# A change to a kernel

A Trainium2 kernel in raw Bass. Each change is traced through the code before it is run; then its result is given, and at the end why.

## The inputs

From the reference program:

~~~python
kernel_name = 'mk_decoder_postln_d2_seqx_r8_3e023a'
~~~

The reference program's inputs, by name, type and shape:

~~~text
x: float32 [4, 512, 128]
ctx_1024: float32 [4, 77, 128]
L0_attn_ln_gamma: float32 [128]
L0_attn_ln_beta: float32 [128]
L0_attn_Wq: float32 [128, 1024]
L0_attn_Wk: float32 [128, 1024]
L0_attn_Wv: float32 [128, 1024]
L0_attn_Wo: float32 [1024, 128]
L0_xattn_Wq: float32 [128, 1024]
L0_xattn_bq: float32 [1024]
L0_xattn_Wk: float32 [128, 1024]
L0_xattn_bk: float32 [1024]
L0_xattn_Wv: float32 [128, 1024]
L0_xattn_bv: float32 [1024]
L0_xattn_Wo: float32 [1024, 128]
L0_xattn_bo: float32 [128]
L0_xattn_ln_gamma: float32 [128]
L0_xattn_ln_beta: float32 [128]
L0_ffn_router_w: float32 [8, 128]
L0_ffn_w1: float32 [8, 512, 128]
L0_ffn_b1: float32 [8, 512]
L0_ffn_w2: float32 [8, 128, 512]
L0_ffn_b2: float32 [8, 128]
L1_attn_Wq: float32 [128, 1024]
L1_attn_Wk: float32 [128, 1024]
L1_attn_Wv: float32 [128, 1024]
L1_attn_Wg: float32 [128, 1024]
L1_attn_Wa: float32 [128, 16]
L1_attn_ba: float32 [16]
L1_attn_Wo: float32 [1024, 128]
L1_attn_gn_w: float32 [1024]
L1_attn_gn_b: float32 [1024]
L1_xattn_Wq: float32 [128, 512]
L1_xattn_Wk: float32 [128, 512]
L1_xattn_Wv: float32 [128, 512]
L1_xattn_Wo: float32 [512, 128]
L1_xattn_bo: float32 [128]
L1_ffn_Wr: float32 [128, 8]
L1_ffn_br: float32 [8]
L1_ffn_W1: float32 [8, 128, 256]
L1_ffn_b1: float32 [8, 256]
L1_ffn_W2: float32 [8, 256, 128]
L1_ffn_b2: float32 [8, 128]
~~~

## The kernel

This version passes the check below. Parts that the changes do not touch are left out, as marked.

~~~python
from contextlib import ExitStack
import concourse.bass as bass
from concourse import mybir
P = 128
ALU = mybir.AluOpType
ACT = mybir.ActivationFunctionType
AX = mybir.AxisListType.X
F32 = mybir.dt.float32
BF16 = mybir.dt.bfloat16
U32 = mybir.dt.uint32
F32R = mybir.dt.float32r
NB = 4
S = 512
NT = S // P
D = 128
DH = 64
C = 77
# ... lines 18 to 25 left out
PB, PC, PD, PE_, PF = 4, 8, 12, 16, 20
# ... lines 27 to 41 left out
    _n += _w
NCOLS = _n
ROWS = {"xg": (0, 128), "xb": (128, 256), "ba": (256, 272), "br": (272, 280)}
# ... lines 45 to 52 stand in the diff
        def sb(name, shape, dt=F32):
            return ctx.enter_context(nc.sbuf_tensor(name, shape, dt))
        sems = {}
        def sem(name):
            if name not in sems:
                sems[name] = ctx.enter_context(nc.semaphore(name))
            return sems[name]
        bank = [ctx.enter_context(nc.psum_tensor(f"bank{i}", [P, S], F32)) for i in range(8)]
        x_ext = sb("x_ext", [P, NB * NT, XW])
        x_all = x_ext[:, :, 0:D]
        xT_all = sb("xT_all", [P, NB, S])
        yT = sb("yT", [P, S])
        res = sb("res", [P, NT, D])
        OT = sb("OT", [P, NPAIR, S])
        with nc.sbuf_tensor("W0_low", [P, 8192], F32R) as W0_low:
            pass
        W0 = sb("W0", [P, 8192])
        with nc.sbuf_tensor("W1_low", [P, 5120], F32R) as W1_low:
            pass
        W1 = sb("W1", [P, 5120])
# ... lines 73 to 80 stand in the diff
        bn2 = sb("bn2", [P, 2 * NT, 6])
        mv2 = sb("mv2", [P, 2 * NT, 2])
        ln2 = sb("ln2", [P, 2, 4, 2 * NT])
        mv = sb("mv", [P, NT, 2])
        lnv = sb("lnv", [P, 6, NT])
        rt = sb("rt", [P, 12, 4, 8])
        ri = sb("ri", [P, 4, 8], U32)
        work = sb("work", [P, WORK])
        gat = sb("gat", [P, 16 * XW])
        xb = gat[:, 0:NT * D]
        oh = sb("oh", [P, NB * NT * 2 * E])
        rk = sb("rk", [P, NB * NT * 2])
        ef = sb("ef", [P, NB * NT * 2])
        wk = sb("wk", [P, NB * NT * 2])
        s1 = sb("s1", [P, NB * NT * 2], U32)
        run = sb("run", [P, (NB * NT + 1) * E])
        msum = sb("msum", [P, NT * E])
        am = sb("am", [P, NT * E])
        tm = sb("tm", [P, NT * 2 * E])
        em = sb("em", [P, TILES0], mybir.dt.int32)
        xr = sb("xr", [P, TILES0], mybir.dt.int32)
        ctu = sb("ctu", [P, E], U32)
        HALF = (slice(0, DH), slice(DH, P))
        def col(name, i=0):
            return cols[:, COLS[name][0] + i:COLS[name][0] + i + 1]
        def const(name, src=cst, start=0):
            a, b = CONSTS[name]
            return src[:, a - start:b - start]
        ident = const("ident")
        upto = const("upto")
        after = const("after")
# ... lines 112 to 132 left out
        masks_in = work[:, end_a + 8:end_a + 8 + NCONSTS - NKEPT]
# ... lines 134 to 151 left out
        elD, a = carve(a, S, 3)
        dmD, a = carve(a, 2 * S, 2)
# ... lines 154 to 169 left out
        lsel_b = [lselD[:, i * 256:(i + 1) * 256].bitcast(BF16) for i in range(2)]
        def v3(ap, n):
            return ap.rearrange("p (n k) -> p n k", n=n)
        wqA, wkA, wvA, woA = (W0[:, i * 1024:(i + 1) * 1024] for i in range(4))
        wqB, wkB, wvB, woB = (W1[:, i * 1024:(i + 1) * 1024] for i in range(4))
        woD = W1[:, 4096:5120]
        wD_high = W0_low[:, 4096:8192]
# ... lines 177 to 182 stand in the diff
            return {0: woA, 1: woB, 3: woD, 4: woE}[ph]
        def o_slot(w, p):
# ... lines 185 to 188 left out
        CROSS = {1: dict(n="B", w0=PB, np=NPAIR, wq=wqB, wk=wkB, wv=wvB, bias=True),
                 4: dict(n="E", w0=PE_, np=HX1 // 2, wq=wqE, wk=wkE, wv=wvE, bias=False)}
        MOE = {2: dict(n="C", w0=PC, ft=FT0, k=2, tiles=TILES0, j0=0, b0=0, r=0, func=ACT.Gelu, w1=0, w2=4096, free="B_s"),
# ... lines 192 to 213 left out
        x_ready, xTp_ready, xT_ready = sem("x_ready"), sem("xTp_ready"), sem("xT_ready")
# ... lines 215 to 217 left out
        consts_ready = sem("consts_ready")
# ... lines 219 to 251 left out
        def take(pe, i, reader, value):
            if i in owner:
                s, n = owner[i]
                pe.wait_ge(s, n)
            owner[i] = (reader, value)
            return bank[i]
# ... lines 258 to 265 left out
        def _(sp):
            sp.dma_start(x_all[:, 0:4, :], T["x"][0].rearrange("(t p) d -> p t d", p=P)).then_inc(dma_in["x0"], 16)
            for i, n in ((0, "L0_attn_Wq"), (2, "L0_attn_Wv")):
                sp.dma_start(W0[:, i * 1024:(i + 1) * 1024], T[n]).then_inc(dma_in["A"], 16)
# ... lines 270 to 279 left out
            for i in range(BLANKS):
                sp.wait_ge(sem("zeroed"), i + 2)
                for ph in (2, 5):
                    blank = T[f"xs{ph}"].rearrange("(n p) d -> p n d", p=P)
                    n = min(16, XS_ROWS // P - 16 * i)
                    sp.dma_start(blank[:, 16 * i:16 * i + n, :], v3(gat[:, 0:n * XW], n)).then_inc(dma_in["zero"], 16)
# ... lines 286 to 320 left out
            sp.dma_start(second(MOE[2]), T["v2"]).then_inc(dma_in["wC"], 16)
# ... lines 322 to 331 left out
            sp.dma_start(second(MOE[5]), T["v5"]).then_inc(dma_in["wF"], 16)
            moe_tiles(MOE[5], 5)
            moe_back(MOE[5])
            for b in range(NB):
                if b % 2:
                    sp.wait_ge(sem("F_x"), b // 2 + 1)
                else:
                    sp.wait_ge(x_ready, PF + b // 2 + 1)
# ... lines 340 to 343 left out
        def _(pe):
            mm = nc.tensor.matmul
# ... lines 346 to 367 left out
            def turn_x(w):
                pe.wait_ge(x_ready, w + 1)
# ... lines 370 to 386 left out
            def a_qk(g, w, ready, done):
# ... lines 388 to 390 left out
                mm(out[:, :], w[:, p * P:(p + 1) * P], xnT[b % 2], start=True, stop=True).then_inc(sem(ready), 1)
            def a_scores(u):
# ... lines 393 to 396 left out
                out = [take(pe, (u + hh) % 3, sem("a_e"), u + hh + 1) for hh in range(2)]
# ... lines 398 to 401 left out
            def a_turn(u):
                pe.wait_ge(sem("a_n"), u + 1)
                out = take(pe, 3 + u % 2, sem("a_pt"), u + 1)
# ... lines 405 to 407 left out
            def a_out(g, k):
                b, p = g // 8, g % 8
                if k == 0:
                    pe.wait_ge(sem("a_pt"), 8 * g + 8)
                    pe.wait_ge(sem("a_vs"), 8 * b + 4 * (p // 4) + 4)
                    take(pe, 5, sem("a_o"), g + 1)
# ... lines 414 to 472 left out
            def cross_scores(c, b, t):
# ... lines 474 to 479 left out
                for p in range(np_):
                    if p % 3 == 0:
                        out = take(pe, p // 3, sem(n + "_sub"), u + 1)
# ... lines 483 to 486 left out
            def cross_turn(c, b, t):
# ... lines 488 to 491 left out
                for q in range(nq):
                    k = nq * u + q
                    out = take(pe, 3 + k % 2, sem(n + "_pt"), k + 1)
# ... lines 495 to 546 left out
            def moe_prefix(m_, b):
# ... lines 548 to 552 left out
                mm(out[:, n:2 * n], after, msum[:, :], start=False, stop=True).then_inc(sem("M_pre"), 1)
            def moe_turn(m_, j):
# ... lines 555 to 557 left out
                nc.tensor.transpose(out[:, 0:P], xgM[J % NX][:, 0:D], ident).then_inc(sem("M_xtp"), 1)
            chosen = {}
            def moe_h(m_, j):
                J = m_["j0"] + j
                pe.wait_ge(sem("M_xT"), J + 1)
                out = take(pe, J % 3, sem("M_h"), J + 1)
# ... lines 564 to 566 left out
            def moe_y(m_, j):
                J, ft = m_["j0"] + j, m_["ft"]
                pe.wait_ge(sem("M_h"), J + 1)
                out = take(pe, 3 + J % 2, sem("M_y"), J + 1)
# ... lines 571 to 595 left out
            def d_alpha(b):
                pe.wait_ge(xT_ready, PC + b + 1)
                out = take_next(pe, ("d_al", b), sem("d_z"), b + 1)
                for t in range(NT):
                    m = mm(out[:, t * H:(t + 1) * H], xT_all[:, b, t * P:(t + 1) * P], rw[:, 16:32], start=True, stop=True)
                m.then_inc(sem("d_al"), 1)
            def d_sums(b):
                pe.wait_ge(sem("d_sp"), b + 1)
                out = take_next(pe, ("d_LT", b), sem("d_LTr"), b + 1)
                for t in range(NT):
                    m = mm(out[0:H, t * P:(t + 1) * P], v3(spD[3], NT)[:, t, :], upto, start=True, stop=True)
                m.then_inc(sem("d_LT"), 1)
                out = take_next(pe, ("d_lc", b), sem("d_lcs"), b + 1)
                mm(out[:, 0:64], upto, spD[3], start=True, stop=True)
                mm(out[:, 64:128], after, spD[3], start=True, stop=True).then_inc(sem("d_lcp"), 1)
            def d_split_wait(b, which, half):
                pe.wait_ge(sem("d_xs"), b + 1)
                if b == 0:
                    pe.wait_ge(sem("d_ws"), D_SPLITS.index((which, half)) + 1)
            def d_v(b, hf, t):
                n = 8 * b + 4 * hf + t
                d_split_wait(b, V_, hf)
                out = take_next(pe, ("d_v", n), sem("d_vs"), n + 1)
                r, at = slice(t * P, (t + 1) * P), V_ * 1024 + hf * S
# ... lines 620 to 640 stand in the diff
                d_split_wait(b, which, p // 4)
                reader = (sem("d_silu"), 2 * g + i + 1) if i < 2 else (sem("d_th"), g + 1)
                out = take_next(pe, ("d_p", g, i), *reader)
                r = slice(which * 1024 + p * P, which * 1024 + (p + 1) * P)
                mm(out[:, :], wD_high[:, r], xh_D[b % 2], start=True, stop=False)
                mm(out[:, :], W1_low[:, r], xh_D[b % 2], start=False, stop=False)
                mm(out[:, :], wD_high[:, r], xl_D[b % 2], start=False, stop=True)\
                    .then_inc(sem("d_gp_" if i == 2 else "d_pp"), 1)
            def d_scores(g):
                pe.wait_ge(sem("d_silu"), 2 * g + 2)
                out = [take(pe, 2 + hh, sem("d_at"), 2 * g + hh + 1) for hh in range(2)]
                for c in range(NT):
                    r = slice(c * P, (c + 1) * P)
                    for hh in range(2):
                        m = mm(out[hh][:, r], kTD[g % 2][HALF[hh], r], qTD[g % 2][HALF[hh], r], start=True, stop=True)
                m.then_inc(sem("d_s"), 1)
            def d_kturn(g):
                out = take(pe, 4, sem("d_kd"), g + 1)
                for c in range(NT):
                    m = nc.tensor.transpose(out[:, c * P:(c + 1) * P], kTD[g % 2][:, c * P:(c + 1) * P], ident)
                m.then_inc(sem("d_kt"), 1)
            def d_state(g):
# ... lines 663 to 665 left out
                out = take(pe, 4, sem("d_st"), g + 1)
                for c in range(NT - 1):
                    m = mm(out[:, c * P:(c + 1) * P], kdD[g % 2][:, c * P:(c + 1) * P],
                           v3(vD[p // 4], NT)[:, c, (p % 4) * P:(p % 4 + 1) * P], start=True, stop=True)
                m.then_inc(sem("d_dl"), 1)
            def d_out(g):
# ... lines 672 to 674 left out
                out = take(pe, 5, sem("d_o"), g + 1)
                for c in range(1, NT):
                    mm(out[:, c * P:(c + 1) * P], stD[g % 2][:, (c - 1) * P:c * P], qeD[g % 3][:, c * P:(c + 1) * P],
                       start=(c == 1), stop=False, skip_group_check=True)
                pe.wait_ge(sem("d_at"), 2 * g + 2)
                for c in range(NT):
                    for hh in range(2):
                        at = hh * S + c * P
                        m = mm(out[hh * DH:(hh + 1) * DH, c * P:(c + 1) * P],
                               v3(vD[p // 4], NT)[:, c, (p % 4) * P + hh * DH:(p % 4) * P + (hh + 1) * DH],
                               atD[g % 3][:, at:at + P], start=False, stop=True, skip_group_check=True)
                m.then_inc(sem("d_pv"), 1)
            def d_mean(k, i):
# ... lines 688 to 690 left out
                mm(out[:, 0:4], block, src, start=True, stop=True).then_inc(sem("d_gp"), 1)
            def phase_d():
# ... lines 693 to 704 stand in the diff
                    b, s = g // 8, g % 8
                    if 1 <= g <= 32:
                        d_state(g - 1)
# ... lines 708 to 714 stand in the diff
                    if g + 1 < 32:
                        d_decay_to(g + 1, 1)
# ... lines 717 to 723 left out
                        d_mean((g - 6) // 4, 0)
                    if s in (3, 7) and g >= 7:
# ... lines 726 to 732 stand in the diff
                            tail(PD + b - 1, s)
                        if s in (2, 3):
# ... lines 735 to 743 stand in the diff
                                d_v(b + 1, 0, 2 * s - 11)
            cross(1)
# ... lines 746 to 750 left out
        def _(act):
            A = nc.scalar.activation
# ... lines 753 to 757 left out
            def tail(w, s):
                ph, b = w // NB, w % NB
                at = tail_steps(w)
                if s == at[0] + out_pieces(w) - 1:
# ... lines 762 to 765 left out
                    if ph in (1, 4):
                        A(yT[:, :], src[:, :], ACT.Identity, bias=col("bo0" if ph == 1 else "bo1")).then_inc(yT_ready, 1)
                    else:
                        A(yT[:, :], src[:, :], ACT.Copy).then_inc(yT_ready, 1)
                if s == at[4]:
                    keep_xT(w)
            def keep_xT(w):
                act.wait_ge(xTp_ready, w + 1)
                A(xT_all[:, w % NB, :], where["xT", w][:, :], ACT.Copy).then_inc(xT_ready, 1)
# ... lines 775 to 781 left out
            def a_v(b, hf, t):
# ... lines 783 to 786 left out
                A(v3(vA[hf], NT)[:, t, :], where["a_v", n][:, :], ACT.Copy).then_inc(sem("a_vs"), 1)
            def a_evac(g, proj, dst, done, scale):
# ... lines 789 to 791 left out
                A(dst[g % 2], where[proj, g][:, :], ACT.Copy, scale=scale).then_inc(sem(done), 1)
# ... lines 793 to 809 left out
            def a_o(g):
# ... lines 811 to 813 left out
                A(OT[:, g % 8, :], bank[5][:, :], ACT.Copy).then_inc(sem("a_o"), 1)
            act.dma_start(cst[:, :], T["consts"][:, 0:NKEPT]).then_inc(dma_in["small"], 16)
            act.dma_start(cols[:, :], T["cols"]).then_inc(dma_in["small"], 16)
            act.dma_start(W0[:, 1024:2048], T["L0_attn_Wk"]).then_inc(dma_in["A"], 16)
            act.dma_start(masks_in, T["consts"][:, NKEPT:NCONSTS]).then_inc(dma_in["masks"], 16)
            loaded(act, "small", DMA_COUNT["small"])
            a_norm_T(0)
            act.wait_ge(consts_ready, 1)
# ... lines 822 to 871 left out
            def cross_exp(c, b, t):
# ... lines 873 to 877 left out
                A(p, p, ACT.Exp, scale=0.125).then_inc(sem(n + "_e"), 1)
# ... lines 879 to 890 left out
            def cross_pt(c, b, t):
# ... lines 892 to 894 left out
                if t == 0 and b:
                    act.wait_ge(sem(n + "_pv"), c["np"] * b)
# ... lines 897 to 926 left out
            def moe_exp(m_, b):
                n = m_["n"]
                act.wait_ge(sem("M_d"), m_["b0"] + b + 1)
                if n == "C":
                    A(lnv[:, 4, :], lnv[:, 3, :], ACT.Exp).then_inc(sem("M_e"), 1)
                else:
                    A(rt[:, 2, :, :], rt[:, 1, :, :], ACT.Exp).then_inc(sem("M_e"), 1)
            def moe(ph):
# ... lines 935 to 941 left out
                for j in range(m_["tiles"]):
# ... lines 943 to 946 left out
                    for f in range(ft):
                        at = ft * P + f
                        i = A(hTM[J % 3][:, f * P:(f + 1) * P], bank[J % 3][:, f * P:(f + 1) * P], m_["func"],
                              bias=slot(m_, J)[:, at:at + 1])
                    i.then_inc(sem("M_h"), 1)
                if ph == 5:
                    for b in (1, 3):
                        act.wait_ge(sem("F_st"), b // 2 + 1)
                        for t in range(NT):
                            x = x_all[:, 4 * b + t, :]
                            i = A(x, x, ACT.Identity, scale=ln2[:, b // 2, 1, NT + t:NT + t + 1],
                                  bias=ln2[:, b // 2, 3, NT + t:NT + t + 1])
                        i.then_inc(sem("F_x"), 1)
            def d_softplus(b):
                act.wait_ge(sem("d_az"), b + 1)
                link(A(spD[2], spD[1], ACT.Exp, scale=-1.0))
                A(spD[2], spD[2], ACT.Ln, bias=1.0).then_inc(sem("d_ln"), 1)
            def d_kdec(b):
# ... lines 965 to 967 left out
                A(kdecD[b % 2], lcD[b % 2][:, 64:128], ACT.Exp, scale=-1.0).then_inc(sem("d_kdec"), 1)
            def d_v(b, hf, t):
                n = 8 * b + 4 * hf + t
                act.wait_ge(sem("d_vp"), n + 1)
                if b and t == 0:
                    act.wait_ge(sem("d_pv"), 8 * b - 8 + 4 * hf + 4)
# ... lines 974 to 993 stand in the diff
                src = where["d_p", g, i][:, :]
                if i < 2:
# ... lines 996 to 998 left out
                    A(tqD[i], src, ACT.Tanh, scale=0.5).then_inc(sem("d_tq"), 1)
                else:
# ... lines 1001 to 1003 left out
                    A(thD[g % 8], src, ACT.Tanh, scale=0.5).then_inc(sem("d_th"), 1)
            def d_o(g):
# ... lines 1006 to 1009 left out
                elif g == 0:
                    act.wait_ge(y_ready, PB + 4)
                A(o_slot(PD + g // 8, g % 8), bank[5][:, :], ACT.Copy).then_inc(sem("d_o"), 1)
            def d_affine(k):
# ... lines 1014 to 1016 left out
                for i in range(4):
                    o = o_slot(PD + b, p0 + i)
                    A(o, o, ACT.Identity, scale=gateD[k % 2][:, i:i + 1], bias=gateD[k % 2][:, 4 + i:5 + i])\
                        .then_inc(sem("d_on"), 1)
            def phase_d():
# ... lines 1022 to 1024 left out
                for t in range(NT):
                    d_v(0, 0, t)
# ... lines 1027 to 1029 left out
                d_decays(0)
                for g in range(32 + 4):
                    b, s = g // 8, g % 8
                    if g + 1 < 32:
                        d_tanh(g + 1, 0)
                        d_tanh(g + 1, 1)
                        d_decays(g + 1)
                    if 1 <= g <= 32:
                        d_tanh(g - 1, 2)
                    if 2 <= g < 34:
                        d_o(g - 2)
                    if s in (0, 4) and g >= 8:
# ... lines 1042 to 1048 stand in the diff
                            tail(PD + b - 1, s)
                        if s in (2, 3):
# ... lines 1051 to 1059 stand in the diff
                                d_v(b + 1, 0, 2 * s - 11)
                d_affine(7)
            cross(1)
# ... lines 1063 to 1067 left out
        def _(dve):
# ... lines 1069 to 1074 left out
            def ln_stats(src):
                for t in range(NT):
                    i = V.bn_stats(bn[:, t, :], src[:, t, :])
                link(i)
                for t in range(NT):
                    i = V.bn_aggr(mv[:, t, :], bn[:, t, :])
                link(i)
                link(V.tensor_scalar(lnv[:, 0, :], mv[:, :, 1], EPS, None, ALU.add))
# ... lines 1083 to 1088 left out
            def ln_rstd():
                rsqrt(lnv[:, 0, :], lnv[:, 2, :], lnv[:, 1, :])
            def ln_apply(src, dst, rstd=True):
                if rstd:
                    ln_rstd()
                for t in range(NT):
                    i = V.tensor_scalar(dst[:, t, :], src[:, t, :], mv[:, t, 0:1], lnv[:, 1, t:t + 1],
                                        ALU.subtract, ALU.mult)
                return i
            def tail(w, s):
# ... lines 1099 to 1101 left out
                if s == at[1]:
                    dve.wait_ge(yt_ready, yn(w) + 1)
                    V.tensor_tensor(res[:, :, :], x, v3(where["yt", w][:, :], NT), ALU.add).then_inc(sem("sum_done"), 1)
# ... lines 1105 to 1107 left out
                if spread_norm(w):
# ... lines 1109 to 1113 left out
                    if s == at[2]:
                        ln_apply(res, x, rstd=False).then_inc(x_ready, 1)
                elif ph == 1:
# ... lines 1117 to 1128 left out
                    if s == at[3]:
                        dve.wait_ge(sem("B_sum2"), b + 1)
                        ln_stats(res)
                        ln_apply(res, x).then_inc(x_ready, 1)
                elif s == at[2]:
                    ln_apply(res, x).then_inc(x_ready, 1)
# ... lines 1135 to 1141 left out
            def a_max(u):
# ... lines 1143 to 1145 left out
                V.tensor_reduce(nmax[:, u % 8:u % 8 + 1], bank[u % 3][:, :], AX, ALU.max, negate=True)\
# ... lines 1147 to 1153 left out
            loaded(dve, "x0")
            ln_stats(x_all[:, 0:4, :])
            ln_apply(x_all[:, 0:4, :], v3(xn, NT)).then_inc(sem("a_xn"), 1)
# ... lines 1157 to 1165 stand in the diff
                if u >= 1:
                    a_norm(u - 1)
                if u < NU:
                    a_max(u)
                if u < NU:
# ... lines 1171 to 1174 left out
                    if b + 1 < NB and s == 23:
                        ln_stats(x_all[:, 4 * b + 4:4 * b + 8, :])
                    if b + 1 < NB and s == 24:
                        ln_rstd()
                    if b + 1 < NB and s == 25:
                        dve.wait_ge(sem("a_xnp"), b + 1)
                        ln_apply(x_all[:, 4 * b + 4:4 * b + 8, :], v3(xn, NT), rstd=False).then_inc(sem("a_xn"), 1)
            def cross_k(c):
# ... lines 1183 to 1185 left out
                for p in range(c["np"]):
                    dve.wait_ge(sem(n + "_kp"), p + 1)
                    src = where[n + "k", p]
                    for hh in range(2):
                        r = slice(hh * DH, (hh + 1) * DH)
# ... lines 1191 to 1320 left out
            def moe_map(m_):
# ... lines 1322 to 1339 left out
                V.tensor_tensor(xr[:, 0:n], row[:, 0:n], const("tile")[:, 0:n], ALU.add).then_inc(sem("M_xi"), 1)
            def moe(ph):
# ... lines 1342 to 1371 left out
                if ph == 2:
                    close_x(m_, 0)
# ... lines 1374 to 1376 left out
            def close_two(m_, b):
                x = x_all[:, 4 * b:4 * b + 8, :]
                dve.wait_ge(x_ready, m_["w0"])
# ... lines 1380 to 1397 left out
                dve.wait_ge(sem("F_st"), b // 2 + 1)
                for t in range(NT):
# ... lines 1400 to 1405 stand in the diff
                dve.wait_ge(sem(f"M_g{b}"), 32 + 16 * (m_["b0"] // NB))
                for k in range(m_["k"]):
                    for t in range(NT):
                        i = V.scalar_tensor_tensor(out=res[:, t, :], in0=gathered(m_, b, t, k), scalar=w[:, t, k:k + 1],
                                                   in1=(res if k else x)[:, t, :], op0=ALU.mult, op1=ALU.add)
                    if k == m_["k"] - 1:
                        i.then_inc(sem("M_cb"), 1)
# ... lines 1413 to 1420 stand in the diff
                    dve.wait_ge(sem("d_gp_"), 8 * (b - 1))
                split_to(xh_D[b % 2], xl_D[b % 2], xT_all[:, b, :]).then_inc(sem("d_xs"), 1)
            def d_split_w(i):
                which, half = D_SPLITS[i]
                r = slice(which * 1024 + half * S, which * 1024 + (half + 1) * S)
                split_to(wD_high[:, r], W1_low[:, r], W1[:, r]).then_inc(sem("d_ws"), 1)
            def d_z(b):
                dve.wait_ge(sem("d_al"), b + 1)
                ba = rows[:, ROWS["ba"][0]:ROWS["ba"][1]].unsqueeze(1).to_broadcast([P, NT, H])
# ... lines 1430 to 1433 left out
            def d_sp(b):
                dve.wait_ge(sem("d_ln"), b + 1)
                V.scalar_tensor_tensor(out=spD[3], in0=spD[0], scalar=0.0, in1=spD[2], op0=ALU.max, op1=ALU.add)\
                    .then_inc(sem("d_sp"), 1)
            def d_lsel(b):
                dve.wait_ge(sem("d_LT"), b + 1)
                split_rows(where["d_LT", b][0:H, :], H, lsel_b[b % 2], ("d_LTr", b + 1)).then_inc(sem("d_lsel"), 1)
# ... lines 1441 to 1454 left out
            def d_kd(g):
# ... lines 1456 to 1460 left out
                kdec = v3(kdecD[b % 2], NT)[:, :, 2 * p:2 * p + 2].unsqueeze(3).to_broadcast([P, NT, 2, DH])
                V.tensor_tensor(kdD[g % 2].rearrange("p (c h d) -> p c h d", c=NT, h=2),
                                bank[4][:, :].rearrange("p (c h d) -> p c h d", c=NT, h=2), kdec, ALU.mult)\
                    .then_inc(sem("d_kd"), 1)
            def d_at(g):
                dve.wait_ge(sem("d_s"), g + 1)
# ... lines 1467 to 1473 stand in the diff
            def d_st(g):
                dve.wait_ge(sem("d_dl"), g + 1)
                dve.wait_ge(sem("d_el"), g + 1)
                if g >= 2:
                    dve.wait_ge(sem("d_pv"), g - 1)
                st, el = v3(stD[g % 2], NT - 1), elD[g % 3]
                own = block.unsqueeze(1).to_broadcast([P, NT - 1, P])
                link(V.scalar_tensor_tensor(out=st, in0=v3(bank[4][:, 0:3 * P], NT - 1), scalar=0.25 * DH, in1=own,
# ... lines 1482 to 1488 left out
            def d_stats(g):
                dve.wait_ge(sem("d_pv"), g + 1)
                V.bn_stats(gn6[:, 0:6], bank[5][:, :]).then_inc(sem("d_bs"), 1)
# ... lines 1492 to 1531 left out
            def phase_d():
# ... lines 1533 to 1539 left out
                d_sp(0)
                d_split_w(2)
                d_lsel(0)
                d_silu(0, 0)
                d_silu(0, 1)
                for g in range(32 + 4):
# ... lines 1546 to 1548 left out
                    if g + 1 < 32:
                        d_silu(g + 1, 0)
                        d_silu(g + 1, 1)
# ... lines 1552 to 1558 stand in the diff
                    if 2 <= g < 34:
                        d_stats(g - 2)
# ... lines 1561 to 1563 left out
                        d_var((g - 7) // 4)
                    if s in (1, 5) and g >= 9:
# ... lines 1566 to 1581 stand in the diff
                d_gated(7, (0, 1, 2, 3))
            cross(1)
            moe(2)
# ... lines 1585 to 1588 left out
        def _(pool):
            G = nc.gpsimd
# ... lines 1591 to 1595 left out
            link(G.memset(gat[:, :], 0.0))
            loaded(pool, "small", DMA_COUNT["small"])
            def blank(i):
                G.tensor_scalar(v3(gat[:, 0:16 * XW], 16)[:, :, D + 1], const("slot")[:, 0:16],
                                float(2 * NB * S + 2048 * i), None, ALU.add).then_inc(sem("zeroed"), 1)
            blank(0)
            G.memset(run[:, 0:E], 0.0).then_inc(sem("zeroed"), 1)
            for u in range(NB * UNITS):
                if u % 16 == 15 and u // 16 + 1 < BLANKS:
                    loaded(pool, "zero", 2 * (u // 16 + 1))
                    blank(u // 16 + 1)
                pool.wait_ge(sem("a_r"), u + 1)
                G.tensor_tensor(pA[u % 5], pA[u % 5], rsum[1][:, u % 8:u % 8 + 1].to_broadcast([P, S]), ALU.mult)\
                    .then_inc(sem("a_n"), 1)
            def tail(w, s):
                b = w % NB
                if w // NB == 1 and s == tail_steps(w)[0]:
                    pool.wait_ge(x_ready, b + 1)
# ... lines 1614 to 1617 left out
                    G.tensor_tensor(v3(xb, NT), x_all[:, 4 * b:4 * b + 4, :], shift, ALU.add).then_inc(sem("B_xb"), 1)
            def cross(ph):
# ... lines 1620 to 1628 left out
                G.memset(kd[DH:P, 0:c["np"], :, 0, :], 0.0).then_inc(sem(n + "_zero"), 1)
                if ph == 1:
                    enter(pool, ph)
                G.memset(vcB[DH:P, :], 0.0).then_inc(sem(n + "_zero"), 1)
# ... lines 1633 to 1637 left out
                for u in range(NB * NT + 3):
                    if 1 <= u < NB * NT + 1:
# ... lines 1640 to 1642 left out
                        G.tensor_tensor(p, p, statB[3 + i][:, 0:hs].unsqueeze(2).to_broadcast([P, hs, C]), ALU.mult)\
                            .then_inc(sem(n + "_n"), 1)
                    cross_tail(tail, c["w0"], u)
                    if u == 15:
                        moe_scatter(MOE[ph + 1], 0)
            def moe_scatter(m_, b):
                pool.wait_ge(sem("M_idx"), m_["b0"] + b + 1)
                if m_["b0"] + b == 0:
                    loaded(pool, "zero", DMA_COUNT["zero"])
                for t in range(NT):
                    for k in range(m_["k"]):
                        G.indirect_dma_start(T["xs2" if m_["n"] == "C" else "xs5"],
                                             bass.IndirectOffsetOnAxis(s1[:, pair(m_, b, t, k)], 0),
                                             x_ext[:, 4 * b + t, :], None).then_inc(sem("M_sc"), 16)
            def moe(ph):
                m_ = MOE[ph]
# ... lines 1659 to 1663 left out
                for j in range(m_["tiles"]):
                    J = m_["j0"] + j
                    pool.wait_ge(sem("M_y"), J + 1)
                    G.indirect_dma_start(T["yt"], bass.IndirectOffsetOnAxis(idM[J % NY], 0), yM[J % NY], None)\
                        .then_inc(sem(f"M_ys{J % NY}"), 16)
# ... lines 1669 to 1675 stand in the diff
                        pool.wait_ge(sem("d_pv"), g - 2)
                    G.tensor_tensor(qeD[g % 3], qTD[g % 2], elD[g % 3], ALU.mult).then_inc(sem("d_qe"), 1)
# ... lines 1678 to 1682 left out
def kernel(**inputs):
    import numpy as np
    import concourse.bacc as bacc
    from concourse.bass_utils import run_bass_kernel_spmd
    I = {k: np.asarray(v) for k, v in inputs.items()}
# ... lines 1688 to 1695 left out
    def expert(w1, w2, b1, b2, ft):
# ... lines 1697 to 1699 left out
        w = np.concatenate([a, c, np.broadcast_to(b2, (P, E, D))], axis=2)
        return np.pad(w, ((0, 0), (0, (XS_ROWS // P - 1) // (CAP // P) + 1 - E), (0, 0))), b
# ... lines 1702 to 1704 left out
    arrays["cols"] = np.concatenate([by_partition(I[k], n) for k, n in (
        ("L0_attn_ln_gamma", 1), ("L0_attn_ln_beta", 1), ("L0_xattn_bq", 8), ("L0_xattn_bk", 8), ("L0_xattn_bv", 8),
        ("L0_xattn_bo", 1), ("L1_attn_gn_w", 8), ("L1_attn_gn_b", 8), ("L1_xattn_bo", 1))], axis=1)
    arrays["rows"] = np.concatenate([I["L0_xattn_ln_gamma"], I["L0_xattn_ln_beta"], I["L1_attn_ba"], I["L1_ffn_br"]])
    arrays["narrow"] = np.concatenate([I["L0_ffn_router_w"].T, I["L1_ffn_Wr"], I["L1_attn_Wa"]], axis=1)
    i = np.arange(P)
    c = np.zeros((P, NCONSTS), np.float32)
    c[:, 0:128] = np.eye(P)
    c[:, 128:256] = i[:, None] <= i[None, :]
    c[:, 256:384] = i[:, None] > i[None, :]
    c[:, 384:512] = (i[:, None] // DH == i[None, :] // DH) * (1.0 / DH)
    c[:, 512:520] = np.arange(E)
    c[:, 520:584] = (np.arange(E)[None, :] <= np.arange(E)[:, None]).reshape(1, E * E)
    c[:, 584:584 + TILES0] = np.arange(TILES0)
# ... lines 1719 to 1725 stand in the diff
    feed = {}
    for k, a in arrays.items():
        a = np.ascontiguousarray(a)
# ... lines 1729 to 1737 left out
~~~

## The check

Each version is built for the chip and then run in the instruction-level simulator with its race detector on. The run must end, and the outputs must be finite and agree with the reference within bounds. A version can fail by a data race, a semaphore race, a deadlock, NaN or inf, wrong values, a read of memory that it has not written, or a refusal by the build. The simulator fills memory that was never written with NaN and refuses most reads of bytes that still belong to an earlier tile. The race detector takes semaphore waits and drains, with what follows from them, as order. Queue order serves between TensorE's matmuls and transposes, except in the row-tile case below; on another engine it does not order a compute instruction's write after an earlier compute instruction's read, whatever the distance. It also counts as data races, when nothing orders them, two engines on one PSUM bank and 32-partition quadrant, reads included; two matmuls from different row tiles of one tiling mode into one bank and quadrant; and two Pool instructions in which different Q7 cores both read or both write the same 16 partitions, the cores being counted from each operand's start partition. A wait on an engine's compute instruction covers its earlier compute instructions. Most reads of SBUF or PSUM bytes last written under another tensor's name are refused, padding included.

## Change 1, to the kernel above

~~~diff
--- before.py
+++ after.py
@@ -45,8 +45,8 @@
 NROWS = 280
 CONSTS = {"ident": (0, 128), "upto": (128, 256), "after": (256, 384), "block": (384, 512), "iota": (512, 520),
           "tri": (520, 584), "tile": (584, 584 + TILES0), "slot": (584 + TILES0, 584 + 2 * TILES0),
-          "sel": (662, 678), "mask": (678, 1190)}
-NCONSTS = 1190
+          "sel": (662, 678)}
+NCONSTS = 678
 NKEPT = 662
 def decoder(nc, T):
     with ExitStack() as ctx:
@@ -73,8 +73,6 @@
         cols = sb("cols", [P, NCOLS])
         rows = sb("rows", [P, NROWS])
         cst = sb("cst", [P, NKEPT])
-        mask = sb("mask", [P, S], BF16)
-        ident_b = sb("ident_b", [P, P], BF16)
         sel = sb("sel", [P, H], BF16)
         rw = sb("rw", [P, 32])
         bn = sb("bn", [P, NT, 6])
@@ -177,6 +175,7 @@
         xh_D, xl_D = ([W0_low[:, 2048 + (2 * i + j) * S:2048 + (2 * i + j + 1) * S] for j in range(2)] for i in range(2))
         Q, K, V_, GATE = range(4)
         D_SPLITS = [(V_, 0), (Q, 0), (K, 0), (GATE, 0), (V_, 1), (Q, 1), (K, 1), (GATE, 1)]
+        SPLITS_AT = {0: (3,), 1: (4,), 2: (5, 6), 3: (7,)}
         wqE, wkE, wvE, woE = (W0[:, i * 512:(i + 1) * 512] for i in range(4))
         ctxT = sb("ctxT", [P, NB * C])
         def out_w(ph):
@@ -620,21 +619,13 @@
                 mm(out[:, :], xh_D[b % 2][:, r], wD_high[:, at:at + S], start=True, stop=False)
                 mm(out[:, :], xl_D[b % 2][:, r], wD_high[:, at:at + S], start=False, stop=False)
                 mm(out[:, :], xh_D[b % 2][:, r], W1_low[:, at:at + S], start=False, stop=True).then_inc(sem("d_vp"), 1)
-            def d_decays(g):
-                b, p = g // 8, g % 8
-                if p == 0:
-                    pe.wait_ge(sem("d_lsel"), b + 1)
-                out = take(pe, 0, sem("d_el"), g + 1)
-                for hh in range(2):
-                    m = mm(out[hh * DH:(hh + 1) * DH, :], sel[:, 2 * p + hh:2 * p + hh + 1].to_broadcast([P, DH]),
-                           lsel_b[b % 2], start=True, stop=True)
-                m.then_inc(sem("d_lp"), 1)
             def d_decay_to(g, hh):
                 b, p = g // 8, g % 8
-                out = take(pe, 1 - hh, sem("d_dm"), 2 * g + hh + 1)
+                if p == 0 and hh == 0:
+                    pe.wait_ge(sem("d_lsel"), b + 1)
+                out = take(pe, hh, sem("d_dm"), 2 * g + hh + 1)
                 mm(out[:, :], sel[:, 2 * p + hh:2 * p + hh + 1].to_broadcast([P, P]), lsel_b[b % 2],
-                   start=True, stop=False)
-                mm(out[:, :], ident_b[:, :], mask[:, :], start=False, stop=True).then_inc(sem("d_la"), 1)
+                   start=True, stop=True).then_inc(sem("d_la"), 1)
             def d_proj(g, i):
                 b, p = g // 8, g % 8
                 which = (Q, K, GATE)[i]
@@ -693,12 +684,13 @@
                 loaded(pe, "D", DMA_COUNT["D"])
                 turn_x(PC)
                 d_alpha(0)
-                for t in range(NT):
+                for t in (0, 1):
                     d_v(0, 0, t)
                 d_sums(0)
+                for t in (2, 3):
+                    d_v(0, 0, t)
                 d_proj(0, 0)
                 d_proj(0, 1)
-                d_decays(0)
                 d_decay_to(0, 0)
                 d_decay_to(0, 1)
                 for g in range(32 + 4):
@@ -708,7 +700,6 @@
                     if g + 1 < 32:
                         d_proj(g + 1, 0)
                         d_proj(g + 1, 1)
-                        d_decays(g + 1)
                         d_decay_to(g + 1, 0)
                     if g < 32:
                         d_scores(g)
@@ -726,7 +717,7 @@
                         d_mean((g - 7) // 4, 1)
                     if g >= 16:
                         tail(PD + b - 2, s + 8)
-                    if g in (1, 5, 9):
+                    if g in (3, 7, 11):
                         turn_x(PC + g // 4 + 1)
                     if g < 32:
                         if b:
@@ -735,9 +726,9 @@
                             d_v(b, 1, 2 * s - 4)
                             d_v(b, 1, 2 * s - 3)
                         if b + 1 < NB:
-                            if s == 2:
+                            if s == 4:
                                 d_alpha(b + 1)
-                            if s == 4:
+                            if s == 5:
                                 d_sums(b + 1)
                             if s in (6, 7):
                                 d_v(b + 1, 0, 2 * s - 12)
@@ -974,20 +965,21 @@
                 A(v3(vD[hf], NT)[:, t, :], where["d_v", n][:, :], ACT.Copy).then_inc(sem("d_vs"), 1)
             def d_decays(g):
                 b, p = g // 8, g % 8
-                act.wait_ge(sem("d_lp"), g + 1)
                 if g >= 3:
                     act.wait_ge(sem("d_st"), g - 2)
                     act.wait_ge(sem("d_qe"), g - 2)
-                A(elD[g % 3], bank[0][:, :], ACT.Exp, scale=-1.0).then_inc(sem("d_el"), 1)
                 if p == 0:
                     act.wait_ge(sem("d_lcs"), b + 1)
                 if g >= 2:
                     act.wait_ge(sem("d_at"), 2 * (g - 1))
                 for hh in range(2):
                     act.wait_ge(sem("d_la"), 2 * g + hh + 1)
+                    i = A(elD[g % 3][HALF[hh], :], bank[hh][HALF[hh], :], ACT.Exp, scale=-1.0)
+                    if hh:
+                        i.then_inc(sem("d_el"), 1)
                     for c in range(NT):
                         k = c * H + 2 * p + hh
-                        i = A(dmD[g % 2][:, (NT * hh + c) * P:(NT * hh + c + 1) * P], bank[1 - hh][:, c * P:(c + 1) * P],
+                        i = A(dmD[g % 2][:, (NT * hh + c) * P:(NT * hh + c + 1) * P], bank[hh][:, c * P:(c + 1) * P],
                               ACT.Exp, scale=-1.0, bias=lcD[b % 2][:, k:k + 1])
                     i.then_inc(sem("d_dm"), 1)
             def d_tanh(g, i):
@@ -1042,7 +1034,7 @@
                         d_affine((g - 8) // 4)
                     if g >= 16:
                         tail(PD + b - 2, s + 8)
-                    if g in (1, 5, 9):
+                    if g in (3, 7, 11):
                         keep_xT(PC + g // 4 + 1)
                     if g < 32:
                         if b:
@@ -1051,9 +1043,9 @@
                             d_v(b, 1, 2 * s - 4)
                             d_v(b, 1, 2 * s - 3)
                         if b + 1 < NB:
-                            if s == 2:
+                            if s == 4:
                                 d_softplus(b + 1)
-                            if s == 4:
+                            if s == 5:
                                 d_kdec(b + 1)
                             if s in (6, 7):
                                 d_v(b + 1, 0, 2 * s - 12)
@@ -1157,9 +1149,7 @@
             loaded(dve, "small", DMA_COUNT["small"])
             loaded(dve, "masks")
             V.tensor_scalar(x_ext[:, :, D + 1], const("slot")[:, 0:NB * NT], 2.0, None, ALU.mult)
-            V.tensor_copy(ident_b[:, :], ident)
-            V.tensor_copy(sel[:, :], const("sel", masks_in, NKEPT))
-            V.tensor_copy(mask[:, :], const("mask", masks_in, NKEPT)).then_inc(consts_ready, 1)
+            V.tensor_copy(sel[:, :], const("sel", masks_in, NKEPT)).then_inc(consts_ready, 1)
             NU = NB * UNITS
             for u in range(NU + 1):
                 b, s, g, j = u // UNITS, u % UNITS, u // 8, u % 8
@@ -1400,6 +1390,18 @@
                     j = V.tensor_scalar(x[:, t, :], x[:, t, :], y[:, t:t + 1], nb[:, t:t + 1], ALU.mult, ALU.add)
                 j.then_inc(x_ready, 1)
             def close_x(m_, b):
+                close_sum(m_, b)
+                ln_stats(res)
+                ln_apply(res, x_all[:, 4 * b:4 * b + 4, :]).then_inc(x_ready, 1)
+            def close_step(m_, b, part):
+                if part == 0:
+                    close_sum(m_, b)
+                elif part == 1:
+                    ln_stats(res)
+                    ln_rstd()
+                elif part == 2:
+                    ln_apply(res, x_all[:, 4 * b:4 * b + 4, :], rstd=False).then_inc(x_ready, 1)
+            def close_sum(m_, b):
                 x = x_all[:, 4 * b:4 * b + 4, :]
                 w = per_pair(wk, m_, b)
                 dve.wait_ge(x_ready, m_["w0"] + b)
@@ -1413,8 +1415,6 @@
                         dve.wait_ge(sem("M_cb"), m_["b0"] + b + 1)
                     else:
                         link(i)
-                ln_stats(res)
-                ln_apply(res, x).then_inc(x_ready, 1)
             def d_split_x(b):
                 dve.wait_ge(xT_ready, PC + b + 1)
                 if b >= 2:
@@ -1467,7 +1467,7 @@
                 if g >= 3:
                     dve.wait_ge(sem("d_pv"), g - 2)
                 for hh in range(2):
-                    dve.wait_ge(sem("d_dm"), 2 * g + hh + 1)
+                    dve.wait_ge(sem("d_mk"), 2 * g + hh + 1)
                     r = slice(hh * S, (hh + 1) * S)
                     V.scalar_tensor_tensor(out=atD[g % 3][:, r], in0=bank[2 + hh][:, :], scalar=0.25, in1=dmD[g % 2][:, r],
                                            op0=ALU.mult, op1=ALU.mult).then_inc(sem("d_at"), 1)
@@ -1552,7 +1552,7 @@
                     if g < 32:
                         d_at(g)
                         d_kd(g)
-                    for i in range(3 + 2 * g, min(5 + 2 * g, len(D_SPLITS))):
+                    for i in SPLITS_AT.get(g, ()):
                         d_split_w(i)
                     if s == 5 and b + 1 < NB:
                         d_split_x(b + 1)
@@ -1566,16 +1566,16 @@
                         d_gated((g - 9) // 4, (0, 1, 2, 3))
                     if g >= 16:
                         tail(PD + b - 2, s + 8)
-                    if g in (0, 4, 8):
-                        close_x(MOE[2], g // 4 + 1)
+                    if g < 12:
+                        close_step(MOE[2], g // 4 + 1, g % 4)
                     if g < 32:
                         if b:
                             tail(PD + b - 1, s)
                         if b + 1 < NB:
-                            if s == 2:
+                            if s == 4:
                                 d_z(b + 1)
                                 d_sp(b + 1)
-                            if s == 4:
+                            if s == 5:
                                 d_lsel(b + 1)
                     if s in (3, 7) and g >= 7:
                         d_gate((g - 7) // 4)
@@ -1669,7 +1669,13 @@
             def phase_d():
                 enter(pool, 3)
                 G.memset(lselD, 0.0).then_inc(sem("d_zero"), 1)
+                zero = pool.to_reg(0.0)
                 for g in range(32):
+                    for hh in range(2):
+                        pool.wait_ge(sem("d_dm"), 2 * g + hh + 1)
+                        dm = v3(dmD[g % 2][:, hh * S:(hh + 1) * S], NT)
+                        G.affine_select(dm, dm, [[0, NT], [1, P]], ALU.is_ge, zero, base=0, channel_multiplier=-1)\
+                            .then_inc(sem("d_mk"), 1)
                     pool.wait_ge(sem("d_silu"), 2 * g + 1)
                     pool.wait_ge(sem("d_el"), g + 1)
                     if g >= 3:
@@ -1719,7 +1725,6 @@
     c[:, 584 + TILES0:584 + 2 * TILES0] = P * np.arange(TILES0)[None, :] + i[:, None]
     for h in range(H):
         c[[h, 32 + h, 64 + h], CONSTS["sel"][0] + h] = 1.0
-    c[:, CONSTS["mask"][0]:CONSTS["mask"][1]] = np.tile((i[:, None] > i[None, :]) * 1e30, (1, NT))
     arrays["consts"] = c
     nc = bacc.Bacc("TRN2", target_bir_lowering=False, num_devices=1)
     T = {}
~~~

### Trace

1. Hunks in diff order.
- CONSTS/NCONSTS: `mask` goes, NCONSTS 678, NKEPT 662.
- SBUF tensors `mask` and `ident_b` go.
- `SPLITS_AT` is new.
- PE: `d_decays` and `d_lp` go. `d_decay_to` uses bank hh instead of 1-hh, one matmul, and takes over the `d_lsel` wait.
- PE `phase_d`: prologue is v0, v1, sums, v2, v3. `turn_x` moves to g 3, 7, 11; alpha to s 4; sums to s 5.
- ACT: elD is filled by halves from banks 0 and 1; the same step moves for `keep_xT`, softplus and kdec.
- DVE: only `sel` is copied. `close_x` is split into parts. `d_at` waits `d_mk`. The split_w schedule, z/sp at s 4 and lsel at s 5 change.
- Pool: `affine_select` on dmD, increments `d_mk`.
- Host: the mask fill goes.

2. Constants. `masks_in` is now 678-662 = 16 columns, and `const("sel", masks_in, NKEPT)` gives columns 0:16. The DMA reads `T["consts"][:, 662:678]`, which the host fills for `sel`. Both sides have 16 columns. `consts_ready` rides on the last copy, and a wait on it covers the earlier DVE work. No printed line still names `mask` or `ident_b`.

3. Does the new mask keep the same triangle? The old one added 1e30 where partition i > column j in each 128 block, so exp(-1e30) gave 0. The new pattern `[[0, NT], [1, P]]`, channel_multiplier -1, is_ge, has value j - i and keeps j >= i. At i = 5, j = 4 the value is -1, filled with 0; at i = j = 5 it is kept. The triangle is identical. Layout: dmD column (NT*hh + c)*P + j; slice hh*S:(hh+1)*S viewed as [P, NT, P] matches, as NT*P = 512 = S.

4. elD contents. Previously partitions hh*64.. held head 2p+hh, and elD = exp(-bank). Now bank hh holds head 2p+hh on all 128 partitions, and `elD[g % 3][HALF[hh], :]` reads the same half of `bank[hh]`. Same numbers. `d_el` is incremented on the hh = 1 half only; the hh = 0 half is earlier on ACT, and a wait covers earlier instructions. Start partitions 0 and 64 match between source and destination.

5. Banks 0 and 1. `take(pe, hh, sem("d_dm"), 2g+hh+1)`: for g = 0 the readers are d_dm 1 and 2. At g = 1, bank 0 waits d_dm 1 and bank 1 waits d_dm 2. The ACT half read of `bank[hh]` stands before the four dm activations whose last raises d_dm, so PE cannot overwrite early. While ACT reads bank 0, PE may write bank 1; different banks do not collide.

6. dmD slots. ACT g = 2 writes dmD[0] after d_at >= 2, which is both halves of g = 0. DVE reached those only after `d_mk` 1 and 2, so Pool's in-place read and write for g = 0 is also ordered. g = 31: d_at >= 60 covers g = 29. Pool reads after d_dm 2g+hh+1, DVE after d_mk 2g+hh+1. The chain is closed for RAW and WAR. elD[g % 3]: g = 3 waits d_st 1 and d_qe 1, as needed for g = 0.

7. Does Pool close a cycle? Pool g: d_dm from ACT iteration g-1, then d_mk, then d_qe, which waits d_silu 2g+1 (DVE iteration g-1) and d_pv g-2. ACT iteration g runs `d_decays(g+1)` with d_qe g-1, from Pool g-2, and d_at 2g, from DVE iteration g-1. For g = 0: ACT fills dm 0, Pool masks, DVE `d_at(0)` runs. For g = 5: ACT needs d_at 10, i.e. DVE iteration 4, which needs d_mk 10, Pool g = 4, after d_qe(3), which needs d_pv 1. All lie earlier. At g = 31, `d_decays` is not called again. No cycle.

8. Q7 cores: `affine_select` has input and output both starting at partition 0, and so has the following tensor_tensor. Every core keeps its own 16 partitions. SBUF only, F32. The fill is `pool.to_reg(0.0)`; no printed line shows whether the builder takes it, and the Trainium skill does not say.

9. Unmasked exponent. Before masking, dm for k > q is exp(sum of softplus between q and k), up to 127 terms. At softplus near 0.69 the sum is about 88.0, against an fp32 limit of about 88.7. With a spread of z the sum can pass it, giving inf in dmD. Does inf travel? Pool selects 0 there before DVE multiplies, because `d_at` waits `d_mk`; a select is not a product, so no inf*0 arises. Nothing else reads dmD. Outputs remain finite. Whether z reaches that size depends on `L1_attn_ba` and `L1_attn_Wa`, whose draws are not printed. A finiteness test on the intermediate itself would be the danger.

10. Prologue order with `take_next`. Its bank list is left out; banks 0 to 5 have fixed users in D, so two rotating banks are assumed. alpha A, v0 B, v1 A (after d_z), LT B (after d_vs 1), lc A (after d_vs 2), v2 B (after d_LTr), v3 A (after d_lcs). ACT must run softplus before its v loop, and `d_lcs` must not come from `d_kdec(0)` behind that loop. Both lines are left out: three lines precede the v loop, and kdec's three hidden lines fit a wait plus a guarded wait. No cycle is shown.

11. Loop order. Every iteration with g + 1 < 32 takes two rotating banks in `d_proj(g+1, 0/1)`, so no tenant of the iteration before stays open past them. LT and lc at s = 5 wait the last two tenants as they did at s = 4; ACT and DVE run tail before kdec and lsel. alpha(1) at g = 4 needs xT from `turn_x` at g = 3; alpha(2) at 12 after 7; alpha(3) at 20 after 11. `turn_x(PC+1)` at g = 3 needs x_ready from part 2 at DVE g = 2. In order.

12. `close_step`: g = 0 sum, 1 stats and rstd, 2 apply, 3 nothing; then 4..6 and 8..10. res, mv and lnv live over iterations. Could the tail of PD+0 clobber them? It starts at g = 8, but its output product needs `d_affine(1)`, at ACT g = 12, so its res write falls after 10. `close_sum` waits `M_cb` at its end, closing RAW on res, and waits x_ready PC+b, closing the WAR against the previous apply. d_var's body is left out.

13. split_w. Index 4 (V,1) at g = 1 precedes d_v at s = 2. Indices 5 and 6 at g = 2 precede the PE proj of g+1 = 4 in iteration 3. Index 7 at g = 3 precedes the gate of pair 4. Indices 3 to 7 appear once each, in order, so d_ws counts stay right. lsel_b[1] for b = 3 is written after d_LT 4, which covers PE's reads for b = 1.

14. Weighing. The riskiest new access is Pool's in-place select between ACT and DVE, closed by `dve.wait_ge(sem("d_mk"), 2 * g + hh + 1)`. What remains possible is an overflow on the way that the select removes, and the left-out bank order in the prologue. Neither is established by a printed line, so a pass is forecast with moderate confidence.

Verdict before the run: it passes the check (chance of passing: 62 in 100).

### Result

The version produced NaN or inf.

~~~text
NonfiniteError: dt.float32@bank1_set:[[512, 128], [1, 128]]_acted has 722 nonfinite elements, 4.40673828125%
~~~

## Trying a fix

Step 9 names the fault. The message's 722 nonfinite elements, 4.40673828125% of a 128 by 128 block read from `bank1`, are the hh = 1 `dmD` exponentials overflowing before Pool's select. The exponent must be bounded before `ACT.Exp`; a mask in the bank would spoil `elD`.

~~~diff
--- before.py
+++ after.py
@@ -75,4 +75,5 @@
         cst = sb("cst", [P, NKEPT])
         sel = sb("sel", [P, H], BF16)
+        nlc = sb("nlc", [P, 2 * NT * H])
         rw = sb("rw", [P, 32])
         bn = sb("bn", [P, NT, 6])
@@ -971,4 +972,6 @@
                 if p == 0:
                     act.wait_ge(sem("d_lcs"), b + 1)
+                    at = (b % 2) * NT * H
+                    link(A(nlc[:, at:at + NT * H], lcD[b % 2][:, 0:NT * H], ACT.Copy, scale=-1.0))
                 if g >= 2:
                     act.wait_ge(sem("d_at"), 2 * (g - 1))
@@ -979,8 +982,10 @@
                         i.then_inc(sem("d_el"), 1)
                     for c in range(NT):
-                        k = c * H + 2 * p + hh
+                        k = (b % 2) * NT * H + c * H + 2 * p + hh
                         i = A(dmD[g % 2][:, (NT * hh + c) * P:(NT * hh + c + 1) * P], bank[hh][:, c * P:(c + 1) * P],
-                              ACT.Exp, scale=-1.0, bias=lcD[b % 2][:, k:k + 1])
-                    i.then_inc(sem("d_dm"), 1)
+                              ACT.Relu, bias=nlc[:, k:k + 1])
+                    link(i)
+                    dm = dmD[g % 2][:, hh * S:(hh + 1) * S]
+                    A(dm, dm, ACT.Exp, scale=-1.0).then_inc(sem("d_dm"), 1)
             def d_tanh(g, i):
                 src = where["d_p", g, i][:, :]
~~~

`ACT.Relu` keeps `bank - lc` at zero or above, so `ACT.Exp` with scale -1.0 stays at most 1, while kept pairs retain their value and Pool still zeroes the rest. `link` orders the negated copy and the in-place exponential. `nlc` takes 512 bytes per partition, less than the removed `mask` and `ident_b` freed. Left-out lines of `link` and `lcD`, and races or later deadlocks that the early stop hid, remain the risks. Chance of passing: 72 in 100.

The patched version passed the check.

The run confirms that bounding the exponent before `ACT.Exp` ends the failure; the patched version was not run on a chip. The patch cures the fault and keeps the folded `elD` and Pool's select. It gives up a single pass: each half takes four Relu calls, a `link` and an Exp. The bank is read for the last time by the Relus but is released only by `d_dm`, after the Exp. `link` and the filling of `lcD` are left out, so the ordering rested on a likely reading of them.

## Why change 1 failed

The deciding rule is that a version fails by "NaN or inf", and the result shows that the simulator applies it to an intermediate, before Pool's select. Before the change, the second matmul, `mm(out[:, :], ident_b[:, :], mask[:, :], ...)`, put 1e30 on the masked entries ahead of the Exp, which gave 0.

A chip would also face the overflowing exponent. If the select replaces rather than multiplies, its outputs could stay finite; that was not run.

The trace in hindsight. Step 9 reached the place, then let it go: "Outputs remain finite" and "A finiteness test on the intermediate itself would be the danger". The check lists "NaN or inf" as a failure of its own, beside the demand that the outputs be finite, so the later select could not close the suspicion.

The step computed 127 * 0.693 = 88.0 against 88.7 and left the rest to inputs whose draws are not printed. Softplus is convex, so any spread of z about 0 raises its mean above 0.693. Over 4 batches, 16 heads and 4 blocks, a margin of 0.7 was very thin. The removed 1e30, added before the Exp, was printed and showed what kept the exponent safe.

"Outputs remain finite" also took `affine_select` to be a pure replacement without support. Step 14 repeated the error by calling the overflow one "that the select removes". The triangle in step 3 and the semaphore chain in step 6 agree with the printed code. The patched version keeps both and passes.

To carry over. When a change moves a mask from before an fp32 Exp to after it, bound the exponent over the masked entries against about 88.7. A later select does not help where the check tests each intermediate for inf.
